# A change to a kernel

A Trainium2 kernel in raw Bass. Each change is traced through the code before it is run; then its result is given, and at the end why.

## The inputs

From the reference program:

~~~python
kernel_name = 'mk_xattn_ffn_d1_seqx_r2_35db0b'
~~~

The reference program's inputs, by name, type and shape:

~~~text
x: float32 [8, 1024, 512]
ctx_1024: float32 [8, 64, 512]
L0_xattn_ln_l_w: float32 [512]
L0_xattn_ln_l_b: float32 [512]
L0_xattn_ln_c_w: float32 [512]
L0_xattn_ln_c_b: float32 [512]
L0_xattn_Wq: float32 [512, 1024]
L0_xattn_Wkv: float32 [512, 2048]
L0_xattn_Wo: float32 [1024, 512]
L0_xattn_bo: float32 [512]
L0_ffn_clip_x: float32 [1]
L0_ffn_clip_down: float32 [1]
L0_ffn_w_gate: float32 [1408, 512]
L0_ffn_w_up: float32 [1408, 512]
L0_ffn_w_down: float32 [512, 1408]
~~~

## The kernel

This version passes the check below. Parts that the changes do not touch are left out, as marked.

~~~python
import numpy as np
import concourse.bass as bass
import concourse.mybir as mybir
from contextlib import ExitStack
fp32 = mybir.dt.float32
fp16 = mybir.dt.float16
bf16 = mybir.dt.bfloat16
i32 = mybir.dt.int32
ALU = mybir.AluOpType
ACT = mybir.ActivationFunctionType
AX = mybir.AxisListType
P = 128
NB, NTOK, D = 8, 1024, 512
SEQ, H, DH = 64, 16, 64
INNER = H * DH
FF = 1408
GT = 512
NG = NB * NTOK // GT
TT = GT // P
DC = D // P
IC = INNER // P
KT = 8
KS = SEQ // KT
FT = FF // P
NCTX = NB * SEQ
# ... lines 26 to 39 left out
PSLOTS = 10
# ... lines 41 to 55 left out
def split_products(nc, out, a_hi, a_lo, b_hi, b_lo, first, last):
    nc.tensor.matmul(out, a_hi, b_hi, start=first, stop=False)
    nc.tensor.matmul(out, a_hi, b_lo, start=False, stop=False)
    return nc.tensor.matmul(out, a_lo, b_hi, start=False, stop=last)
class Counter:
    def __init__(self, eng, sem):
        self.eng, self.sem, self.n = eng, sem, 0
# ... lines 63 to 68 left out
def attention(nc, ctx, sem, keep, vectors, ctx_in, wq, wkv, wo, x_in, w_gate, w_up, w_down, kv_d, fold_d, x1_d, gate_up_q, down_q):
    sb = lambda n, s, d: ctx.enter_context(nc.sbuf_tensor(n, s, d))
    M = sb("M", [P, 2, DC, KT, P], fp16)
    kvb = sb("kvb", [P, 2, 2, IC, SEQ], fp16)
    cT = sb("cT", [P, 2, DC, NCTX], fp16)
    y = sb("y", [P, 2, D], fp32)
    y16 = sb("y16", [P, 2, 2, D], fp16)
    yT = sb("yT", [P, 2, 2, DC, GT], fp16)
    x = sb("x", [P, 4, TT, D], fp32)
    E = sb("E", [P, 2, KT, GT], fp32)
    p16 = sb("p16", [P, PSLOTS, 2, GT], fp16)
    VW = sb("VW", [P, 2, KT, D], fp16)
    esum = sb("esum", [P, GT], fp32)
    rtok = sb("rtok", [P, TT, H], fp32)
    rexp = sb("rexp", [P, TT, H, KS], fp32)
    stage = E[:, 1].rearrange("p t n -> p (t n)").bitcast(fp16).rearrange("p (k a q n) -> p k a q n", k=4, a=2, q=2)
# ... lines 85 to 89 left out
    st1 = sb("st1", [P, TT, 6], fp32)
    raw = sb("ffn_raw", [P, FF], fp32)
    quant = sb("ffn_quant", [P, FF], bf16)
    inv = sb("ffn_row_inv", [P, 2], fp32)
    magic = keep.magic
    cx, cf = E[:, 0, 0:TT], E[:, 0, TT:KT]
# ... lines 96 to 107 stand in the diff
    q_parts_flat = raw[:, 5 * P:6 * P].bitcast(fp16).rearrange("p (a n) -> p a n", a=2)
    bias_rows_sb, bias_sel = rexp[0:H].rearrange("p t h s -> p (t h s)"), esum
    cxs = sb("cx_stats", [P, TT, 6], fp32)
    cmv = sb("cx_mean_var", [P, TT, 2], fp32)
    cr = sb("cx_rstd", [P, 3, TT], fp32)
    cols = sb("vector_cols", [P, 4, DC], fp32)
    ones = sb("ones_row", [P, P], fp32)
    amax = sb("amax", [P, 8], fp32)
    reach = sb("amax_all", [P, 8], fp32)
    SL, SB, SC, WK, WQ, WV, WO = 0, 1, 2, 4, 5, 6, 7
    sc = sb("operand_scales", [P, 2, 8], fp32)
    ccol = sb("context_cols", [P, 2, DC], fp32)
    mcol = sb("key_cols", [P, DC], fp32)
    qb = sb("q_bias", [P, IC], fp32)
    tmp = sb("scale_tmp", [P, 4], fp32)
    wmax = sb("weight_max", [P, 4, DC], fp32)
    misc = ctx.enter_context(nc.psum_tensor("misc", [P, 512], fp32))
    ring = [ctx.enter_context(nc.psum_tensor(f"ring{i}", [P, 512], fp32)) for i in range(4)]
    po = [ctx.enter_context(nc.psum_tensor(f"po{i}", [P, 512], fp32)) for i in range(2)]
    pd = ctx.enter_context(nc.psum_tensor("pd", [P, 512], fp32))
    x_loaded = [sem(f"x_loaded{i}") for i in range(4)]
    x1_stored = [sem(f"x1_stored{i}") for i in range(4)]
    keys_loaded, values_loaded, kv_stored = sem("keys_loaded"), sem("values_loaded"), sem("kv_stored")
    made, ld_vec, ld_c, ld_w, ld_misc = sem("const_made"), sem("ld_vec"), sem("ld_c"), [[sem(f"ld_w{k}_{c}") for c in range(DC)] for k in range(4)], sem("ld_misc")
    const_turned, step, sig = sem("const_turned"), sem("open_step"), sem("clip_exp")
# ... lines 133 to 138 stand in the diff
    qb_ready, qb_split = sem("qb_ready"), sem("qb_split")
    bias_rows, rows_out, bias_all, biases = sem("bias_rows"), sem("rows_out"), sem("bias_all"), sem("biases")
    out_known = sem("out_known")
    fold_spilled, fold_loaded = [sem(f"fold_spilled{k}") for k in range(4)], sem("fold_loaded")
    ln_step, ln_y, y_hi, y_lo = sem("ln_step"), sem("ln_y"), sem("y_hi"), sem("y_lo")
    y_turned = [sem("y_turned0"), sem("y_turned1")]
    scores, capped, floored, exps, sums = sem("scores"), sem("capped"), sem("floored"), sem("exps"), sem("sums")
# ... lines 146 to 149 left out
    m_psum, m_hi, m_lo = sem("m_psum"), sem("m_hi"), sem("m_lo")
# ... lines 151 to 153 left out
    keep.done = dict(scores=scores, m_psum=m_psum, v_psum=v_psum, f_spilled=f_spilled, x1_stored=x1_stored, x1_seen=x1_seen)
    xg = x_in.rearrange("b (j t p) d -> (b j) p t d", j=2, p=P)
    M2 = M[:, :, :, :, :].rearrange("p a c t (w u) -> p a c t w u", w=2)
    fold_units = fold_d.rearrange("a q r t n -> a (q r t) n").rearrange("a (h k p) n -> a k p h n", h=2, p=P)
    last_p16 = yT[:, :, :, :, :].rearrange("p j a c n -> p (j a c n)").rearrange("p (t a n) -> p t a n", t=KT, a=2)
    unit_tiles = lambda u: (2 * u, 2 * u + 1) if u < FT else ()
    unit_size = lambda u: 2 * D if u < FT else FF
    fold_operand = lambda b, kind: kv16[kind][:, 0] if b == 0 else kvb[:, kind]
    scaled_before = lambda u: 2 * min(u, FT) + max(u - FT, 0)
    def probs(g, a, t):
        return last_p16[:, t, a] if g == NG - 1 else p16[:, (KT * g + t) % PSLOTS, a]
# ... lines 165 to 174 left out
    def half_of(kind, a, n):
        return kv16[kind][:, :, a, n, :]
    def pair_product(n):
        return po[n % 2][:].rearrange("p (b s) -> p b s", b=NB)
    def on_sync(sp):
        def load_keys(b):
            wait(sp, m_psum, 8 * b)
# ... lines 182 to 185 left out
        def store_kv(kind):
            sp.wait_ge(kv_hi[kind], IC)
            sp.wait_ge(kv_lo[kind], IC)
            sp.dma_start(kv_d[:, :, kind].rearrange("b p n -> p b n"),
                         kv16[kind].rearrange("p b a c s -> p b (a c s)")).then_inc(kv_stored, 16)
            sp.wait_ge(kv_stored, 16 * kind + 16)
# ... lines 192 to 200 stand in the diff
                sp.dma_start(wq32[:, c], wq_of[:, c]).then_inc(ld_w[1][c], 16)
            for c in range(DC):
                sp.dma_start(wk32[:, c], wkv_of[0][:, c]).then_inc(ld_w[0][c], 16)
            load_x(0)
            load_x(1)
            bo, clip_x, clip_down = vectors[4:7]
# ... lines 207 to 209 left out
            for c in range(DC):
                sp.dma_start(wv32[:, c], wkv_of[1][:, c]).then_inc(ld_w[2][c], 16)
# ... lines 212 to 214 left out
        def turn(g, t):
# ... lines 216 to 218 left out
            sp.dma_start_transpose(yT[:, g % 2, :, :, t * P:(t + 1) * P].rearrange("p a c n -> p (a c) n"),
# ... lines 220 to 228 left out
            wait(sp, outs, 4 * s)
            for k in range(4):
                sp.wait_ge(fold_spilled[k], 32 * b + 32)
            for a in range(2):
                sp.dma_start(VW[:, a], fold_d[a].rearrange("q r t n -> (q r) t n")).then_inc(fold_loaded, 16)
        def load_unit(u):
# ... lines 235 to 240 stand in the diff
                    sp.dma_start(raw[:, k * D:(k + 1) * D], src).then_inc(f_loaded, 16)
            else:
                sp.dma_start(raw[:], w_down.rearrange("(c p) i -> c p i", p=P)[u - FT]).then_inc(f_loaded, 16)
        def spill_unit(u):
            sp.wait_ge(f_rounded, u + 1)
            if u < FT:
                sp.dma_start(gate_up_q.rearrange("(u t p) d -> u p t d", t=2, p=P)[u],
                             quant[:, 0:2 * D].rearrange("p (t d) -> p t d", t=2)).then_inc(f_spilled, 16)
            else:
                sp.dma_start(down_q.rearrange("(c p) i -> c p i", p=P)[u - FT], quant[:]).then_inc(f_spilled, 16)
        def store_x1(g):
# ... lines 252 to 257 stand in the diff
        sp.wait_ge(q_lo, IC)
# ... lines 259 to 264 stand in the diff
            if 1 <= s <= UNITS:
                load_unit(s - 1)
            if s + 1 < NG:
                turn(s + 1, 0)
                turn(s + 1, 1)
            if 4 <= s + 2 < NG:
                load_x(s + 2)
# ... lines 272 to 281 stand in the diff
            if bv is not None:
                load_fold(bv, s)
            if s > 0:
                store_x1(s - 1)
            if bv is not None and bv + 1 < NB:
                load_values(bv + 1)
            if bv is not None and 1 <= bv and bv + 1 < NB:
# ... lines 289 to 291 left out
    def on_gpsimd(pool):
# ... lines 293 to 297 left out
        do(nc.gpsimd.affine_select(out=keep.head_rows[:], in_=keep.head_rows[:], compare_op=ALU.is_ge, fill=0.0,
                                   base=0, pattern=[[1, P]], channel_multiplier=-KS))
        do(nc.gpsimd.affine_select(out=keep.head_rows[:], in_=keep.head_rows[:], compare_op=ALU.is_ge, fill=0.0,
                                   base=KS - 1, pattern=[[-1, P]], channel_multiplier=KS))
# ... lines 302 to 311 left out
        def add_up(g, t):
            pool.wait_ge(exps, 8 * g + t + 1)
            if t == 1:
                wait(pool, dens, g)
                nc.gpsimd.tensor_tensor(esum[:], E[:, g % 2, 0], E[:, g % 2, 1], ALU.add).then_inc(sums, 1)
# ... lines 317 to 322 stand in the diff
        for s in range(NG):
            more = s + 1 < NG
            for t in range(1, KT):
                add_up(s, t)
                if more and t >= 4:
# ... lines 328 to 330 left out
    def on_scalar(act):
        def high_y(g, t):
            act.wait_ge(ln_y, 4 * g + t + 1)
            wait(act, y_turned[t % 2], 32 * g + 16 * (t // 2))
            nc.scalar.activation(y16[:, t % 2, 0], y[:, t % 2], ACT.Copy).then_inc(y_hi, 1)
        def fold_key(b, u):
            act.wait_ge(m_psum, 8 * b + u + 1)
            nc.scalar.activation(M2[:, 0, u // 2, :, u % 2, :], ring[u % 4][:].rearrange("p (t u) -> p t u", t=KT),
                                 ACT.Copy, scale=mcol[:, u // 2:u // 2 + 1]).then_inc(m_hi, 1)
        def fold_value(b, q):
# ... lines 341 to 343 left out
            nc.scalar.activation(stage[:, q // 2, 0, q % 2], ring[q % 4][:], ACT.Copy, scale=VALUE_GAIN).then_inc(v_hi, 1)
        def fold(s, u):
            if keys_folded_in(s) is not None:
                fold_key(keys_folded_in(s), u)
            elif values_folded_in(s) is not None:
                fold_value(values_folded_in(s), u)
        def cap(g, t):
# ... lines 351 to 356 left out
            if t == 0 and g in (0, 2):
                act.wait_ge(biases, g // 2 + 1)
            nc.scalar.activation(E[:, g % 2, t], ring[t % 4][:], ACT.Relu, scale=keep.score_scale[:],
                                 bias=keep.score_bias[:, k:k + 1]).then_inc(capped, 1)
        def floor(g, t):
            act.wait_ge(capped, 8 * g + t + 1)
            nc.scalar.activation(E[:, g % 2, t], E[:, g % 2, t], ACT.Relu, scale=-1.0, bias=keep.bounds[:, 0:1]).then_inc(floored, 1)
        def exp(g, t):
            act.wait_ge(floored, 8 * g + t + 1)
            nc.scalar.activation(E[:, g % 2, t], E[:, g % 2, t], ACT.Exp, bias=keep.bounds[:, 1:2]).then_inc(exps, 1)
# ... lines 367 to 373 stand in the diff
                wait(act, outs, 4 * (g - 1) if t < PSLOTS - KT else 4 * g)
            nc.scalar.activation(probs(g, 0, t), E[:, g % 2, t], ACT.Copy).then_inc(prob_hi, 1)
        def rescale(g):
            act.wait_ge(x_biased, 4 * g + 4)
            if g == 0:
                act.wait_ge(out_known, 1)
            nc.scalar.activation(x[:, g % 4], x[:, g % 4], ACT.Copy, scale=keep.out_unscale[:]).then_inc(x_scaled, 1)
        def scale_unit(u):
            act.wait_ge(f_known, u + 1)
            for k in range(2) if u < FT else range(1):
                part = slice(k * D, (k + 1) * D) if u < FT else slice(0, FF)
                nc.scalar.activation(raw[:, part], raw[:, part], ACT.Identity, scale=inv[:, k:k + 1], bias=magic[:, 0:1]).then_inc(f_scaled, 1)
        def weight_high(kind, chunks):
            for c in chunks:
# ... lines 388 to 396 stand in the diff
            act.wait_ge(kv_ready[kind], n + 1)
            nc.scalar.activation(half_of(kind, 0, n), pair_product(n), ACT.Copy).then_inc(kv_hi[kind], 1)
        def q_high(n):
            if n == 0:
                act.wait_ge(scales, 3)
            act.wait_ge(q_turned, n + 1)
            nc.scalar.activation(keep.wqT16[:, 0, n, :], ring[n % 4][:], ACT.Copy, scale=sc[:, 0, WQ:WQ + 1]).then_inc(q_hi, 1)
        def wo_high():
            act.wait_ge(scales, 5)
            for k in range(DC):
                nc.scalar.activation(keep.wo16[:, 0, 2 * k:2 * k + 2], wo32[:, 2 * k:2 * k + 2], ACT.Copy, scale=sc[:, 0, WO:WO + 1]).then_inc(o_hi, 1)
        act.wait_ge(scales, 1)
        for c in range(DC):
            act.wait_ge(c_turned, c + 1)
            nc.scalar.activation(cT[:, 0, c, :], ring[c][:], ACT.Identity, scale=ccol[:, 0, c:c + 1], bias=ccol[:, 1, c:c + 1]).then_inc(c_hi, 1)
            nc.scalar.activation(cf[:, c], ring[c][:], ACT.Identity, scale=ccol[:, 0, c:c + 1], bias=ccol[:, 1, c:c + 1]).then_inc(c_full, 1)
        weight_high(0, range(DC))
        act.wait_ge(ld_misc, 48)
        nc.scalar.activation(keep.clips[:], keep.clips[:], ACT.Exp, scale=-1.0).then_inc(sig, 1)
        act.wait_ge(magic_set, 2)
        kv_high(0, 0)
        kv_high(0, 1)
        q_high(0)
        q_high(1)
# ... lines 421 to 428 stand in the diff
            more = s + 1 < NG
            for t in range(KT):
                cap(s, t)
                if s > 0 and t < 6:
                    high(s - 1, t + 2)
                floor(s, t)
# ... lines 435 to 447 stand in the diff
                if t == 0 and 1 <= s <= UNITS:
                    scale_unit(s - 1)
                if s == 0 and t == 1:
                    rescale(0)
                if more and t == 1:
# ... lines 453 to 455 left out
        for t in range(2, KT):
            high(NG - 1, t)
    def on_vector(dve):
        def norm_stats(g):
            dve.wait_ge(x_loaded[g % 4], 16 * (g // 4) + 16)
            base = LN_STEPS * g
            for t in range(TT):
                nc.vector.bn_stats(st[:, t, :], x[:, g % 4, t, :]).then_inc(ln_step, 1)
        def norm_aggregates(g):
            base = LN_STEPS * g
            for t in range(TT):
                dve.wait_ge(ln_step, base + t + 1)
                nc.vector.bn_aggr(mv[:, t, :], st[:, t, :]).then_inc(ln_step, 1)
        def norm_rstd(g):
            base = LN_STEPS * g + 2 * TT
            dve.wait_ge(ln_step, base)
            nc.vector.tensor_scalar(rv[:], mv[:, :, 1], 1.0 + EPS, EPS * EPS, ALU.mult, ALU.add).then_inc(ln_step, 1)
            dve.wait_ge(ln_step, base + 1)
            rsqrt(nc, dve, rs[:], rv[:], rt[:], ln_step, base + 1)
            nc.vector.tensor_scalar(rs[:], rs[:], LN_GAIN, None, ALU.mult).then_inc(ln_step, 1)
            dve.wait_ge(ln_step, base + 1 + RSQRT_OPS + 1)
        def norm_rows(g, t):
            wait(dve, y_lo, 4 * g + t - 1)
            nc.vector.tensor_scalar(y[:, t % 2], x[:, g % 4, t], mv[:, t, 0:1], rs[:, t:t + 1], ALU.subtract, ALU.mult).then_inc(ln_y, 1)
        def low_y(g, t):
            dve.wait_ge(y_hi, 4 * g + t + 1)
            nc.vector.tensor_tensor(y16[:, t % 2, 1], y[:, t % 2], y16[:, t % 2, 0], ALU.subtract).then_inc(y_lo, 1)
        def fold_key(b, u):
            dve.wait_ge(m_hi, 8 * b + u + 1)
            nc.vector.scalar_tensor_tensor(M2[:, 1, u // 2, :, u % 2, :], ring[u % 4][:].rearrange("p (t u) -> p t u", t=KT),
                                           mcol[:, u // 2:u // 2 + 1], M2[:, 0, u // 2, :, u % 2, :], ALU.mult, ALU.subtract).then_inc(m_lo, 1)
        def fold_value(b, q):
            dve.wait_ge(v_hi, 8 * b + q + 1)
            nc.vector.scalar_tensor_tensor(stage[:, q // 2, 1, q % 2], ring[q % 4][:], VALUE_GAIN, stage[:, q // 2, 0, q % 2],
                                           ALU.mult, ALU.subtract).then_inc(v_lo, 1)
        def fold(s, u):
            if keys_folded_in(s) is not None:
                fold_key(keys_folded_in(s), u)
            elif values_folded_in(s) is not None:
                fold_value(values_folded_in(s), u)
        def invert(g):
            dve.wait_ge(dens, g + 1)
            nc.vector.reciprocal(rtok[:].rearrange("p t h -> p (t h)"), pd[:, 0:TT * H]).then_inc(rdens, 1)
            dve.wait_ge(rdens, 2 * g + 1)
            nc.vector.tensor_copy(rexp[:], rtok[:].rearrange("p t (h a) -> p t h a", a=1).broadcast_to((P, TT, H, KS))).then_inc(rdens, 1)
        def divide(g, t):
# ... lines 502 to 504 left out
            nc.vector.tensor_tensor(E[:, g % 2, t], E[:, g % 2, t], pd[:], ALU.mult).then_inc(prob, 1)
        def low(g, t):
            dve.wait_ge(prob_hi, 8 * g + t + 1)
            nc.vector.tensor_tensor(probs(g, 1, t), E[:, g % 2, t], probs(g, 0, t), ALU.subtract).then_inc(prob_lo, 1)
        def take(g, t):
# ... lines 510 to 513 left out
            nc.vector.tensor_tensor_reduce(xt, po[t % 2][:], xt, keep.out_scale[:], -3e38,
# ... lines 515 to 536 left out
        def norm(g):
            norm_stats(g)
            norm_aggregates(g)
            norm_rstd(g)
        do = Counter(dve, step)
        spreads = [0]
        def spread(k0, k1):
            for k in range(k1 - k0):
                ins = nc.vector.tensor_scalar(diag[:, k], keep.ident32[:], amax[:, k0 + k:k0 + k + 1], None, ALU.mult)
            ins.then_inc(spread_in, 1)
        def largest(k0, k1):
# ... lines 548 to 550 left out
            do(nc.vector.tensor_reduce(reach[:, k0:k1], misc[:, 0:n * P].rearrange("p (k n) -> p k n", k=n), AX.X, ALU.max))
# ... lines 552 to 558 left out
        def weight_scale(k, w32, loaded):
            for c in range(DC):
                if k != WO or c == 0:
                    dve.wait_ge(loaded[c], 16)
                nc.vector.tensor_reduce(wmax[:, k - WK, c:c + 1], w32[:, c], AX.X, ALU.max, apply_absolute_value=True).then_inc(step, 1)
            do.n += DC
            dve.wait_ge(step, do.n)
            do(nc.vector.tensor_reduce(amax[:, k:k + 1], wmax[:, k - WK], AX.X, ALU.max))
            spread(k, k + 1)
        def weight_known(k):
            largest(k, k + 1)
            operand_scale(k, k + 1, KV_TOP if k in (WK, WV) else OPER_TOP).then_inc(scales, 1)
            dve.wait_ge(scales, {WK: 2, WQ: 3, WV: 4, WO: 5}[k])
        def weight_low(kind, c):
            k = (WK, WV)[kind]
            dve.wait_ge(w_hi[kind], c + 1)
            nc.vector.scalar_tensor_tensor(w16[kind][:, 1, c], (wk32, wv32)[kind][:, c], sc[:, 0, k:k + 1], w16[kind][:, 0, c],
                                           ALU.mult, ALU.subtract).then_inc(w_lo[kind], 1)
        def kv_low(kind, n):
            dve.wait_ge(kv_hi[kind], n + 1)
            nc.vector.tensor_tensor(half_of(kind, 1, n), pair_product(n), half_of(kind, 0, n), ALU.subtract).then_inc(kv_lo[kind], 1)
        def q_low(n):
            dve.wait_ge(q_hi, n + 1)
            nc.vector.scalar_tensor_tensor(keep.wqT16[:, 1, n, :], ring[n % 4][:], sc[:, 0, WQ:WQ + 1], keep.wqT16[:, 0, n, :],
                                           ALU.mult, ALU.subtract).then_inc(q_lo, 1)
        def wo_low(k):
            dve.wait_ge(o_hi, k + 1)
            nc.vector.scalar_tensor_tensor(keep.wo16[:, 1, 2 * k:2 * k + 2], wo32[:, 2 * k:2 * k + 2], sc[:, 0, WO:WO + 1],
                                           keep.wo16[:, 0, 2 * k:2 * k + 2], ALU.mult, ALU.subtract).then_inc(o_lo, 1)
        def vectors_known():
# ... lines 589 to 593 left out
            do(nc.vector.tensor_reduce(keep.own_row[:], keep.ident32[:].rearrange("p (h s) -> p s h", s=KS), AX.X, ALU.add))
            dve.wait_ge(const_turned, 2)
            do(nc.vector.tensor_scalar(keep.head_cols[:], misc[:, 4 * DC:4 * DC + H], 1.0 / PROB_GAIN, None, ALU.mult))
            do(nc.vector.tensor_copy(cols[:].rearrange("p k c -> p (k c)"), misc[:, 0:4 * DC]))
            do(nc.vector.tensor_reduce(amax[:, 0:4], cols[:], AX.X, ALU.max, apply_absolute_value=True))
            spread(0, 4)
            largest(0, 4)
            do(nc.vector.tensor_tensor(reach[:, SC:SC + 1], reach[:, SC:SC + 1], reach[:, SC + 1:SC + 2], ALU.add))
            do(nc.vector.tensor_scalar(reach[:, SC:SC + 1], reach[:, SC:SC + 1], LN_REACH, None, ALU.mult))
            do(operand_scale(SL, SC + 1, OPER_TOP))
            do(nc.vector.tensor_scalar(mcol[:], cols[:, 0, :], sc[:, 0, SL:SL + 1], KEY_GAIN * 2.0 ** -OPER_TOP, ALU.mult, ALU.mult))
# ... lines 605 to 611 stand in the diff
                do(nc.vector.bn_aggr(cmv[:, t, :], cxs[:, t, :]))
            do(nc.vector.tensor_scalar(cr[:, 2], cmv[:, :, 1], EPS, None, ALU.add))
            rsqrt(nc, dve, cr[:, 0], cr[:, 2], cr[:, 1], step, do.n)
            do.n += RSQRT_OPS
            for t in range(TT):
                nc.vector.tensor_scalar(cx[:, t, :], cx[:, t, :], cmv[:, t, 0:1], cr[:, 0, t:t + 1], ALU.subtract, ALU.mult).then_inc(c_centred, 1)
        def split_q_bias():
            dve.wait_ge(qb_ready, 1)
            do(nc.vector.tensor_scalar(tmp[:, 0:1], sc[:, 0, WQ:WQ + 1], sc[:, 0, SB:SB + 1], Q_BIAS_GAIN, ALU.mult, ALU.mult))
            do(nc.vector.tensor_scalar(qb[:], pd[:, 0:IC], tmp[:, 0:1], None, ALU.mult))
            rows = (slice(0, 64), slice(64, 128))
            at = (slice(0, IC * H, H + 1), slice(IC, IC * H, H + 1))
            for h in range(2):
                do(nc.vector.tensor_copy(q_parts_flat[rows[h], 0, at[h]], qb[rows[h], :]))
                nc.vector.tensor_tensor(q_parts_flat[rows[h], 1, at[h]], qb[rows[h], :], q_parts_flat[rows[h], 0, at[h]],
                                        ALU.subtract).then_inc(qb_split, 1)
# ... lines 628 to 634 left out
        def bias_rows_out(k):
            dve.wait_ge(bias_rows, k + 1)
            at = slice(0, SEQ) if k == 0 else slice(SEQ, NCTX)
            nc.vector.tensor_copy(bias_rows_sb[:, at], misc[0:H, at]).then_inc(rows_out, 1)
        def score_biases(k):
            dve.wait_ge(bias_all, k + 1)
# ... lines 641 to 647 stand in the diff
        def output_scales():
            do(nc.vector.tensor_tensor(tmp[:, 3:4], sc[:, 1, WO:WO + 1], sc[:, 1, SC:SC + 1], ALU.mult))
            do(nc.vector.tensor_scalar(keep.out_scale[:], tmp[:, 3:4], sc[:, 1, WV:WV + 1], 1.0 / (PROB_GAIN * CTX_GAIN * VALUE_GAIN),
                                       ALU.mult, ALU.mult))
            nc.vector.reciprocal(keep.out_unscale[:], keep.out_scale[:]).then_inc(out_known, 1)
            dve.wait_ge(sig, 1)
# ... lines 654 to 658 left out
        weight_scale(WK, wk32, ld_w[0])
        norm_stats(0)
        weight_known(WK)
        for c in range(DC):
            dve.wait_ge(c_full, c + 1)
            nc.vector.tensor_tensor(cT[:, 1, c, :], cf[:, c], cT[:, 0, c, :], ALU.subtract).then_inc(c_lo, 1)
        for c in range(DC):
            weight_low(0, c)
        weight_scale(WQ, wq32, ld_w[1])
# ... lines 668 to 689 stand in the diff
            if u == 3:
# ... lines 691 to 701 stand in the diff
            ahead = s + 2 < NG
            for t in range(KT):
                if s > 0 and t < 6:
                    divide(s - 1, t + 2)
                if s > 0 and t < 7:
                    low(s - 1, t + 1)
                if more and t % 2 == 0:
                    norm_rows(s + 1, t // 2)
# ... lines 710 to 733 stand in the diff
            if s > 0:
                take(s - 1, 0)
# ... lines 736 to 744 stand in the diff
                if s > 0:
# ... lines 746 to 752 stand in the diff
                for u in FOLD_AFTER[2]:
                    fold(s, u)
                divide(s, 0)
                if s > 0:
                    take(s - 1, 3)
# ... lines 758 to 765 left out
        for t in range(2, KT):
# ... lines 767 to 770 left out
        low(last, KT - 1)
# ... lines 772 to 777 left out
    def on_tensor(pe):
        def ring_free(s, t):
            if s == 0:
                pe.wait_ge(m_lo, 4 + t + 1)
            elif keys_folded_in(s - 1) is not None:
                pe.wait_ge(m_lo, 8 * keys_folded_in(s - 1) + 4 + t + 1)
            elif values_folded_in(s - 1) is not None:
# ... lines 785 to 787 left out
        def score(g, t):
# ... lines 789 to 796 left out
            for c in range(DC):
                ins = split_products(nc, ring[t % 4][:], M[:, 0, c, t], M[:, 1, c, t], yT[:, g % 2, 0, c], yT[:, g % 2, 1, c],
                                     c == 0, c == DC - 1)
            ins.then_inc(scores, 1)
        def denominators(g):
            pe.wait_ge(sums, 7 * g + 7)
            wait(pe, prob, 8 * g)
            for t in range(TT):
                ins = nc.tensor.matmul(pd[:, t * H:(t + 1) * H], esum[:, t * P:(t + 1) * P], keep.head_cols[:], start=True, stop=True)
            ins.then_inc(dens, 1)
        def turn_back(g):
            pe.wait_ge(rdens, 2 * g + 2)
            for t in range(TT):
                ins = nc.tensor.transpose(pd[:, t * P:(t + 1) * P], rexp[:, t].rearrange("p h s -> p (h s)"), keep.ident32[:])
            ins.then_inc(rden_turned, 1)
        def fold_keys(b, c):
            u = 2 * c
            kb = fold_operand(b, 0)
# ... lines 815 to 818 left out
            elif b == 0:
                pe.wait_ge(kv_lo[0], IC)
                pe.wait_ge(q_lo, IC)
            else:
                pe.wait_ge(capped, 8 * (2 * b - 1) + 4 + u + 2)
            w = slice(c * P, (c + 1) * P)
            for q in range(IC):
# ... lines 826 to 834 stand in the diff
        def fold_values(b, k):
            u = 2 * k
            vb = fold_operand(b, 1)
            if k == 0 and b > 0:
                pe.wait_ge(values_loaded, 16 * b)
            if k == 0 and b == 0:
                pe.wait_ge(kv_lo[1], IC)
# ... lines 842 to 846 left out
            for n, (i, j) in enumerate(SPLITS):
                for h in range(2):
                    at = slice(64 * h, 64 * h + 64)
                    for half in range(2):
                        q = u + half
                        ins = nc.tensor.matmul(ring[(u + h) % 4][64 * half:64 * half + 64, :], vb[at, i, q, :],
                                               keep.wo16[at, j, q], start=(n == 0), stop=(n == 2), tile_position=(64 * h, 64 * half))
                    if n == 2:
                        ins.then_inc(v_psum, 1)
        def fold(s, u):
# ... lines 857 to 860 left out
            elif values_folded_in(s) is not None:
                fold_values(values_folded_in(s), u // 2)
        def output(g, t, between):
            if t == 0:
                pe.wait_ge(fold_loaded, 32 * (g // 2 + 1))
            if g == 0 and t < 2:
                pe.wait_ge(kv_lo[1], IC)
            wait(pe, outs_taken, 4 * g + t - 1)
            w = slice(t * P, (t + 1) * P)
            for k in range(KT):
                if t == 0:
                    pe.wait_ge(prob_lo, 8 * g + k + 1)
                ins = split_products(nc, po[t % 2][:], probs(g, 0, k)[:, w], probs(g, 1, k)[:, w], VW[:, 0, k], VW[:, 1, k],
                                     k == 0, k == KT - 1)
                if k == 1 and t in (1, 2):
                    between(t - 1)
            ins.then_inc(outs, 1)
        spreads = [0]
        def spread(n):
            spreads[0] += 1
            pe.wait_ge(spread_in, spreads[0])
            for k in range(n):
                ins = nc.tensor.matmul(misc[:, k * P:(k + 1) * P], ones[:], diag[:, k], start=True, stop=True)
            ins.then_inc(spread_out, 1)
# ... lines 885 to 897 stand in the diff
            for c in range(DC):
                ins = nc.tensor.matmul(pd[:, n:n + 1], wq32[:, c, n * P:(n + 1) * P], cols[:, 1, c:c + 1], start=(c == 0), stop=(c == DC - 1))
            if n == IC - 1:
                ins.then_inc(qb_ready, 1)
        def bias_product(k):
            b0, b1 = (0, 1) if k == 0 else (1, NB)
            for n in range(IC):
                for m, (i, j) in enumerate(SPLITS):
                    ins = nc.tensor.matmul(misc[0:H, SEQ * b0:SEQ * b1], q_parts_flat[:, i, n * H:(n + 1) * H], kv16[0][:, b0:b1, j, n, :],
                                           start=(n == 0 and m == 0), stop=(n == IC - 1 and m == 2))
            ins.then_inc(bias_rows, 1)
        def bias_expand(k):
            pe.wait_ge(rows_out, k + 1)
            at = slice(0, SEQ) if k == 0 else slice(SEQ, NCTX)
            nc.tensor.matmul(misc[:, at], keep.head_rows[:], bias_rows_sb[:, at], start=True, stop=True).then_inc(bias_all, 1)
        def turn_q(n):
# ... lines 914 to 917 left out
            for c in range(DC):
                ins = nc.tensor.transpose(ring[n % 4][:, c * P:(c + 1) * P], wq32[:, c, n * P:(n + 1) * P], keep.ident32[:])
            ins.then_inc(q_turned, 1)
        pe.wait_ge(made, 5)
        nc.tensor.transpose(misc[:, 4 * DC:4 * DC + H], keep.head_rows[:], keep.ident32[0:H, 0:H]).then_inc(const_turned, 1)
        pe.wait_ge(ld_vec, 64)
        nc.tensor.transpose(misc[:, 0:4 * DC], vec_rows, keep.ident32[0:4 * DC, 0:4 * DC]).then_inc(const_turned, 1)
        spread(4)
        for c in range(DC):
            pe.wait_ge(ld_w[1][c], 16)
        for n in range(4):
            project_bias(n)
        for t in range(TT):
            pe.wait_ge(c_centred, t + 1)
            for c in range(DC):
                ins = nc.tensor.transpose(ring[c][:, t * P:(t + 1) * P], cx[:, t, c * P:(c + 1) * P], keep.ident32[:])
# ... lines 934 to 936 left out
        spread(1)
        for n in range(5, IC):
            project_bias(n)
        product(0, 0)
        product(0, 1)
        turn_q(0)
        turn_q(1)
        spread(1)
# ... lines 945 to 950 stand in the diff
        bias_product(0)
        for c in range(2, 3):
            fold_keys(0, c)
        bias_expand(0)
        for c in range(3, DC):
            fold_keys(0, c)
        for s in range(NG):
# ... lines 958 to 988 stand in the diff
            output(NG - 1, t, lambda k: None)
    return on_sync, on_gpsimd, on_scalar, on_vector, on_tensor
def ffn(nc, ctx, sem, keep, gate_up_q, down_q, x1_d, h_d, out):
    sb = lambda n, s, d: ctx.enter_context(nc.sbuf_tensor(n, s, d))
    w = keep.w
# ... lines 994 to 1044 left out
    def fetch(sp):
        sp.wait_ge(done["f_spilled"], 16 * FT)
        sp.wait_ge(done["m_psum"], 8 * NB)
        sp.wait_ge(done["v_psum"], 8 * NB)
        for k in range(2):
            sp.dma_start_transpose((wg, wu)[k], gate_up_q[k * FF:(k + 1) * FF]).then_inc(w_turned[k], 16)
        sp.wait_ge(done["scores"], KT * NG)
# ... lines 1052 to 1054 left out
    def range_of_rows(dve, first, last):
        c = Counter(dve, step)
        c.n = do[0]
        part = slice(first, last)
# ... lines 1059 to 1238 left out
    def on_tensor(pe):
        def up(g, i):
            n = FT * g + i
            at = slice(i * P, (i + 1) * P)
            if i == 0 and g == 0:
                pe.wait_ge(x_kept0, TT)
            elif i == 0:
# ... lines 1246 to 1249 left out
            for c in range(DC):
                ins = nc.tensor.matmul(pg[n % 4][:], wg[:, c, at], xqT[:, g % 2, c], start=(c == 0), stop=(c == DC - 1))
# ... lines 1252 to 1255 left out
            for c in range(DC):
                ins = nc.tensor.matmul(pu[n % 4][:], wu[:, c, at], xqT[:, g % 2, c], start=(c == 0), stop=(c == DC - 1))
# ... lines 1258 to 1285 left out
def program(nc, x, ctx_in, ln_l_w, ln_l_b, ln_c_w, ln_c_b, wq, wkv, wo, bo, clip_x, clip_down, w_gate, w_up, w_down, out):
    with ExitStack() as ctx:
# ... lines 1288 to 1290 left out
        keep.head_cols = sb("head_cols", [P, H], fp32)
        keep.head_rows = sb("head_rows", [H, P], fp32)
        keep.own_row = sb("own_row", [P, KS], fp32)
# ... lines 1294 to 1296 left out
        keep.score_bias = sb("score_bias", [P, NCTX // KS], fp32)
# ... lines 1298 to 1311 left out
        keep.wqT16 = halves[:, 0:2 * IC * D].rearrange("p (a c n) -> p a c n", a=2, c=IC)
        keep.wo16 = halves[:, 2 * IC * D:4 * IC * D].rearrange("p (a c n) -> p a c n", a=2, c=IC)
        gate_up_q = nc.dram_tensor("gate_up_quant", [2 * FF, D], bf16).ap()
        down_q = nc.dram_tensor("down_quant", [D, FF], bf16).ap()
        kv_d = nc.dram_tensor("kv_parts", [NB, P, 2, 2 * IC * SEQ], fp16).ap()
        fold_d = nc.dram_tensor("value_fold", [2, IC, 16, KT, D], fp16).ap()
        x1_d = nc.dram_tensor("x1_rows_d", [NG, P, TT, D], fp32).ap()
        h_d = nc.dram_tensor("hidden", [NG, P, FT, GT], fp32).ap()
        with ExitStack() as signals:
            sem = lambda n: signals.enter_context(nc.semaphore(n))
            with ExitStack() as mem:
                first = attention(nc, mem, sem, keep, (ln_l_w, ln_l_b, ln_c_w, ln_c_b, bo, clip_x, clip_down), ctx_in, wq, wkv, wo, x, w_gate, w_up, w_down, kv_d, fold_d, x1_d, gate_up_q, down_q)
# ... lines 1324 to 1350 left out
def kernel(**inputs):
# ... lines 1352 to 1357 left out
    for name in _INS:
        a = _np.ascontiguousarray(inputs[name])
        arrays[f"in_{name}_dram"] = a
        args.append(nc.dram_tensor(f"in_{name}_dram", a.shape, _mybir.dt.from_np(a.dtype), kind="ExternalInput").ap())
    for i, (shape, dtype) in enumerate(_OUTS):
        dt = _mybir.dt.from_np(_np.dtype(dtype))
        args.append(nc.dram_tensor(f"out_{i}_dram", shape, dt, kind="ExternalOutput").ap())
# ... lines 1365 to 1368 left out
~~~

## The check

Each version is built for the chip and then run in the instruction-level simulator with its race detector on. The run must end, and the outputs must be finite and agree with the reference within bounds. A version can fail by a data race, a semaphore race, a deadlock, NaN or inf, wrong values, a read of memory that it has not written, or a refusal by the build. The simulator fills memory that was never written with NaN and refuses most reads of bytes that still belong to an earlier tile. The race detector takes semaphore waits and drains, with what follows from them, as order. Queue order serves between TensorE's matmuls and transposes, except in the row-tile case below; on another engine it does not order a compute instruction's write after an earlier compute instruction's read, whatever the distance. It also counts as data races, when nothing orders them, two engines on one PSUM bank and 32-partition quadrant, reads included; two matmuls from different row tiles of one tiling mode into one bank and quadrant; and two Pool instructions in which different Q7 cores both read or both write the same 16 partitions, the cores being counted from each operand's start partition. A wait on an engine's compute instruction covers its earlier compute instructions. Most reads of SBUF or PSUM bytes last written under another tensor's name are refused, padding included.

## Change 1, to the kernel above

~~~diff
--- before.py
+++ after.py
@@ -96,12 +96,13 @@
     wide = lambda half: half.rearrange("p (c n) -> p c n", c=DC)
     wk32 = wide(M[:, :, :, :, :].rearrange("p a c t u -> p (a c t u)").bitcast(fp32))
     wq32 = wide(x[:, 2:4].rearrange("p g t d -> p (g t d)"))
-    wv32, wo32 = wide(E[:, 1].rearrange("p t n -> p (t n)")), E[:, 1]
+    wv32, wo32 = wide(E[:, 1].rearrange("p t n -> p (t n)")), E[:, 0]
     halves16 = lambda flat: flat.rearrange("p (a c n) -> p a c n", a=2, c=DC)
     parts16 = lambda flat: flat.rearrange("p (b a c s) -> p b a c s", b=NB, a=2, c=IC)
     vw_flat = VW[:, :, :, :].rearrange("p a t n -> p (a t n)")
     p_flat = p16[:, :, :, :].rearrange("p k a n -> p (k a n)")[:, 0:2 * DC * INNER]
-    w16 = [halves16(vw_flat), halves16(p_flat)]
+    w16 = [halves16(vw_flat), halves16(M[:, :, :, :, :].rearrange("p a c t u -> p (a c t u)"))]
+    cTv = yT[:, 1]
     kv16 = [parts16(p_flat), parts16(vw_flat)]
     diag = raw[:, 0:4 * P].rearrange("p (k n) -> p k n", k=4)
     vec_rows = raw[0:4 * DC, 4 * P:5 * P]
@@ -133,6 +134,7 @@
     c_centred, c_turned, c_hi, c_full, c_lo = sem("c_centred"), sem("c_turned"), sem("c_hi"), sem("c_full"), sem("c_lo")
     w_hi, w_lo = [sem("wk_hi"), sem("wv_hi")], [sem("wk_lo"), sem("wv_lo")]
     kv_ready, kv_hi, kv_lo = [sem("k_ready"), sem("v_ready")], [sem("k_hi"), sem("v_hi16")], [sem("k_lo"), sem("v_lo16")]
+    c_ordered = sem("c_ordered")
     q_turned, q_hi, q_lo = sem("q_turned"), sem("q_hi"), sem("q_lo")
     o_hi, o_lo = sem("wo_hi"), sem("wo_lo")
     spread_in, spread_out, scales = sem("spread_in"), sem("spread_out"), sem("scales")
@@ -192,9 +194,7 @@
         def load_opening():
             for k, v in enumerate(vectors[0:4]):
                 sp.dma_start(vec_rows[DC * k:DC * k + DC, :], v.rearrange("(c p) -> c p", p=P)).then_inc(ld_vec, 16)
-            for b in range(NB):
-                at = slice(SEQ * (b % 2), SEQ * (b % 2) + SEQ)
-                sp.dma_start(cx[at, b // 2], ctx_in[b].rearrange("(t s) d -> s t d", s=KS)).then_inc(ld_c, 16)
+            sp.dma_start(cx, ctx_in.rearrange("b s d -> (b s) d").rearrange("(t p) d -> p t d", p=P)).then_inc(ld_c, 16)
             wkv_of = wkv.rearrange("(c p) (k n) -> k p c n", p=P, k=2)
             wq_of = wq.rearrange("(c p) n -> p c n", p=P)
             for c in range(DC):
@@ -235,6 +235,7 @@
             wait(sp, f_rounded, u)
             if u == 0:
                 sp.wait_ge(out_known, 1)
+                sp.wait_ge(biases, 2)
             if u < FT:
                 for k, n in enumerate(unit_tiles(u)):
                     src = (w_gate, w_up)[n // FT].rearrange("(t p) d -> t p d", p=P)[n % FT]
@@ -252,6 +253,8 @@
             sp.wait_ge(x1_seen, g + 1)
             sp.dma_start(x1_d[g], x[:, g % 4]).then_inc(x1_stored[g % 4], 16)
         load_opening()
+        sp.wait_ge(c_lo, DC)
+        sp.dma_start(wo32, wo.rearrange("(c p) n -> p c n", p=P)).then_inc(ld_w[3][0], 16)
         for t in range(TT):
             turn(0, t)
         store_kv(0)
@@ -259,6 +262,7 @@
         for g in range(2, 4):
             load_x(g)
         load_keys(1)
+        store_kv(1)
         for s in range(STEPS):
             if 1 < s <= UNITS + 1:
                 spill_unit(s - 2)
@@ -272,10 +276,6 @@
             if s + 1 < NG:
                 turn(s + 1, 2)
                 turn(s + 1, 3)
-            if s == 0:
-                sp.wait_ge(w_lo[1], DC)
-                sp.dma_start(wo32, wo.rearrange("(c p) n -> p c n", p=P)).then_inc(ld_w[3][0], 16)
-                store_kv(1)
             bv = values_folded_in(s)
             if bv is not None:
                 spill_fold(bv)
@@ -317,6 +317,11 @@
             else:
                 pool.wait_ge(sums, 7 * g + t - 1)
                 nc.gpsimd.tensor_tensor(esum[:], esum[:], E[:, g % 2, t], ALU.add).then_inc(sums, 1)
+        pool.wait_ge(c_lo, DC)
+        for a in range(2):
+            for c in range(DC):
+                nc.gpsimd.tensor_copy(cTv[:, a, c].rearrange("p (b s t) -> p b s t", b=NB, s=KS),
+                                      cT[:, a, c].rearrange("p (b t s) -> p b s t", b=NB, s=KS)).then_inc(c_ordered, 1)
         pool.wait_ge(ld_misc, 48)
         for t in range(TT):
             bias(0, t)
@@ -367,7 +372,8 @@
         def high(g, t):
             act.wait_ge(prob, 8 * g + t + 1)
             if g == 0 and t == 0:
-                act.wait_ge(kv_ready[1], IC)
+                act.wait_ge(bias_rows, 2)
+                act.wait_ge(kv_stored, 16)
             if g == NG - 1:
                 act.wait_ge(scores, KT * NG)
             else:
@@ -388,9 +394,7 @@
                 if c == 0:
                     act.wait_ge(scales, (2, 4)[kind])
                 if c == 0 and kind == 1:
-                    act.wait_ge(m_psum, 8)
-                    act.wait_ge(bias_rows, 2)
-                    act.wait_ge(kv_stored, 16)
+                    act.wait_ge(w_lo[0], DC)
                 nc.scalar.activation(w16[kind][:, 0, c], (wk32, wv32)[kind][:, c], ACT.Copy,
                                      scale=sc[:, 0, (WK, WV)[kind]:(WK, WV)[kind] + 1]).then_inc(w_hi[kind], 1)
         def kv_high(kind, n):
@@ -421,8 +425,14 @@
         for n in range(2, IC):
             kv_high(0, n)
             q_high(n)
-            if 3 <= n < 7:
-                high_y(0, n - 3)
+            if n >= 4:
+                weight_high(1, (n - 4,))
+        for n in range(IC):
+            kv_high(1, n)
+            if n < 4:
+                high_y(0, n)
+            if n == 3:
+                wo_high()
         for u in range(8):
             fold_key(0, u)
         for s in range(NG):
@@ -435,13 +445,6 @@
                 if more and t % 2 == 1:
                     high_y(s + 1, t // 2)
                 exp(s, t)
-                if s == 0 and t >= 4:
-                    weight_high(1, (t - 4,))
-            if s == 0:
-                for n in range(IC):
-                    kv_high(1, n)
-                    if n == 4:
-                        wo_high()
             for t in range(TT):
                 for u in FOLD_AFTER[t]:
                     fold(s, u)
@@ -605,7 +608,7 @@
             nc.vector.tensor_scalar(ccol[:].rearrange("p k c -> p (k c)"), cols[:, 2:4, :].rearrange("p k c -> p (k c)"), sc[:, 0, SC:SC + 1],
                                     CTX_GAIN, ALU.mult, ALU.mult).then_inc(scales, 1)
         def context_norm():
-            dve.wait_ge(ld_c, 16 * NB)
+            dve.wait_ge(ld_c, 16)
             for t in range(TT):
                 do(nc.vector.bn_stats(cxs[:, t, :], cx[:, t, :]))
             for t in range(TT):
@@ -641,7 +644,7 @@
             b0, b1 = (0, 1) if k == 0 else (1, NB)
             at, to = slice(SEQ * b0, SEQ * b1), slice(KT * b0, KT * b1)
             do(nc.vector.tensor_tensor(bias_sel[:, at].rearrange("p (b t s) -> p b t s", t=KT, s=KS),
-                                       misc[:, at].rearrange("p (b s t) -> p b t s", t=KT, s=KS),
+                                       misc[:, at].rearrange("p (b t s) -> p b t s", t=KT, s=KS),
                                        keep.own_row[:].rearrange("p (a c s) -> p a c s", a=1, c=1).broadcast_to((P, b1 - b0, KT, KS)), ALU.mult))
             do(nc.vector.tensor_reduce(keep.score_bias[:, to], bias_sel[:, at].rearrange("p (n s) -> p n s", s=KS), AX.X, ALU.add))
             nc.vector.tensor_scalar(keep.score_bias[:, to], keep.score_bias[:, to], tmp[:, 2:3], CLIP, ALU.mult, ALU.add).then_inc(biases, 1)
@@ -668,22 +671,43 @@
         kv_low(0, 0)
         kv_low(0, 1)
         weight_known(WQ)
-        norm_aggregates(0)
         q_low(0)
         q_low(1)
         kv_low(0, 2)
         q_low(2)
+        weight_scale(WV, wv32, ld_w[2])
+        kv_low(0, 3)
+        q_low(3)
+        weight_known(WV)
+        kv_low(0, 4)
+        q_low(4)
+        norm_aggregates(0)
+        kv_low(0, 5)
+        q_low(5)
         norm_rstd(0)
-        norm_rows(0, 0)
-        for n in range(3, IC):
+        for n in range(6, IC):
             kv_low(0, n)
             q_low(n)
-            if n < 7:
-                low_y(0, n - 3)
+        norm_rows(0, 0)
+        norm_rows(0, 1)
+        for c in range(DC):
+            weight_low(1, c)
+        kv_low(1, 0)
+        weight_scale(WO, wo32.rearrange("p (c k) n -> p c (k n)", c=DC), ld_w[3])
+        kv_low(1, 1)
+        kv_low(1, 2)
+        low_y(0, 0)
+        norm_rows(0, 2)
+        weight_known(WO)
+        for n in range(3, IC):
+            kv_low(1, n)
             if n < 6:
-                norm_rows(0, n - 2)
-            if n == 6:
-                split_q_bias()
+                low_y(0, n - 2)
+            if n == 3:
+                norm_rows(0, 3)
+            if n >= 4:
+                wo_low(n - 4)
+        split_q_bias()
         score_scales()
         for u in range(8):
             fold_key(0, u)
@@ -691,11 +715,8 @@
                 bias_rows_out(0)
             if u == 5:
                 score_biases(0)
-        weight_scale(WV, wv32, ld_w[2])
-        bias_rows_out(1)
         norm_stats(1)
         norm_aggregates(1)
-        score_biases(1)
         norm_rstd(1)
         for s in range(NG):
             more = s + 1 < NG
@@ -710,24 +731,10 @@
                 if more and t % 2 == 1:
                     low_y(s + 1, t // 2)
                 if s == 0 and t == 1:
-                    weight_known(WV)
-                if s == 0 and t >= 4:
-                    weight_low(1, t - 4)
+                    bias_rows_out(1)
+                if s == 0 and t == 3:
+                    score_biases(1)
             if s == 0:
-                for n in range(IC):
-                    kv_low(1, n)
-                    if n == 0:
-                        invert(0)
-                    if n == 1:
-                        norm_stats(2)
-                        norm_aggregates(2)
-                    if n == 2:
-                        norm_rstd(2)
-                    if n == 3:
-                        weight_scale(WO, wo32.rearrange("p (c k) n -> p c (k n)", c=DC), ld_w[3])
-                        weight_known(WO)
-                    if n >= 4:
-                        wo_low(n - 4)
                 output_scales()
             if 1 <= s <= UNITS:
                 unit_range(s - 1)
@@ -736,9 +743,8 @@
             if more:
                 for u in FOLD_AFTER[0]:
                     fold(s, u)
-            if s > 0:
-                invert(s)
-            if ahead and s > 0:
+            invert(s)
+            if ahead:
                 norm_stats(s + 2)
                 norm_aggregates(s + 2)
             if more:
@@ -746,7 +752,7 @@
                     take(s - 1, 1)
                 for u in FOLD_AFTER[1]:
                     fold(s, u)
-                if ahead and s > 0:
+                if ahead:
                     norm_rstd(s + 2)
                 if s > 0:
                     take(s - 1, 2)
@@ -826,9 +832,9 @@
                 for n, (i, j) in enumerate(SPLITS):
                     for h in range(2):
                         at = slice(64 * h, 64 * h + 64)
-                        out = ring[(u + h) % 4][:].rearrange("p (t q s) -> p q s t", t=KT, q=IC)[:, q]
+                        out = ring[(u + h) % 4][:].rearrange("p (t q s) -> p t q s", t=KT, q=IC)[:, :, q, :]
                         ins = nc.tensor.matmul(out, keep.wqT16[at, i, q, w],
-                                               kb[at, j, q, :].rearrange("p (s t) -> p s t", t=KT),
+                                               kb[at, j, q, :].rearrange("p (t s) -> p t s", t=KT),
                                                start=(n == 0), stop=(n == 2), tile_position=(64 * h, 0))
                         if q == IC - 1 and n == 2:
                             ins.then_inc(m_psum, 1)
@@ -885,13 +891,17 @@
         def product(kind, n):
             if n >= 2:
                 pe.wait_ge(kv_lo[kind], n - 1)
+            elif kind == 1:
+                pe.wait_ge(kv_lo[0], IC - 1 + n)
+            if n == 0 and kind == 1:
+                pe.wait_ge(c_ordered, 2 * DC)
             w = slice(n * P, (n + 1) * P)
             for c in range(DC):
                 if n == 0:
                     pe.wait_ge(c_lo, c + 1)
                     pe.wait_ge(w_hi[kind], c + 1)
                     pe.wait_ge(w_lo[kind], c + 1)
-                ins = split_products(nc, po[n % 2][:], w16[kind][:, 0, c, w], w16[kind][:, 1, c, w], cT[:, 0, c, :], cT[:, 1, c, :],
+                ins = split_products(nc, po[n % 2][:], w16[kind][:, 0, c, w], w16[kind][:, 1, c, w], (cT, cTv)[kind][:, 0, c, :], (cT, cTv)[kind][:, 1, c, :],
                                      c == 0, c == DC - 1)
             ins.then_inc(kv_ready[kind], 1)
         def project_bias(n):
@@ -945,6 +955,12 @@
         for n in range(2, IC):
             product(0, n)
             turn_q(n)
+            if n == 4:
+                spread(1)
+        for n in range(IC):
+            product(1, n)
+            if n == 2:
+                spread(1)
         for c in range(2):
             fold_keys(0, c)
         pe.wait_ge(qb_split, 2)
@@ -958,31 +974,21 @@
             more = s + 1 < NG
             for t in range(KT):
                 score(s, t)
-                if s == 0 and t == 0:
+                if s == 0 and t == 1:
                     pe.wait_ge(biases, 1)
                     bias_product(1)
-                if s == 0 and t == 2:
+                if s == 0 and t == 4:
                     bias_expand(1)
-                if s == 0 and t == 4:
-                    pe.wait_ge(biases, 2)
-                    spread(1)
             def between(k):
                 if k == 0:
                     denominators(s)
                 else:
                     turn_back(s)
-            if s == 0:
-                for n in range(IC):
-                    product(1, n)
-                    if n == 1:
-                        between(0)
-                    if n == 3:
-                        between(1)
-                    if n == 4:
-                        spread(1)
             for t in range(TT):
                 if s > 0:
                     output(s - 1, t, between)
+                elif t in (1, 2):
+                    between(t - 1)
                 for u in FOLD_AFTER[t]:
                     fold(s, u)
         for t in range(TT):
~~~

### Trace

1. Hunks in order.
 - Aliases: `wo32` moves from `E[:,1]` to `E[:,0]` (over `cx`, `cf`). `w16[1]` moves from `p16` to `M` (over `wk32`). `cTv` is new, in `yT[:,1]`.
 - `c_ordered` is a new semaphore.
 - The context load becomes one DMA, columns `(b t s)` instead of `(b s t)`.
 - `load_unit(0)` also waits `biases` 2.
 - SP loads `wo32` after `c_lo`; `store_kv(1)` leaves step 0 for the opening.
 - Pool copies `cT` into `cTv`.
 - ACT: `high(0,0)` waits `bias_rows` 2 and `kv_stored` 16; `weight_high(1)`, `kv_high(1)` and `wo_high` move to the opening.
 - DVE: `ld_c` count 16; `misc` view `(b t s)`; WV/WO work moves to the opening; `bias_rows_out(1)` and `score_biases(1)` move into step 0 at t = 1 and t = 3; `invert(0)` and norm 2 take the common path.
 - PE: new fold views; `product(1,n)` in the opening on `cTv`; `bias_product(1)` after score 1, `bias_expand(1)` after score 4; `between` at t = 1, 2 of step 0.

2. Column order. Row `b*64 + t*8 + s` lands in column `(b t s)`. Keys keep it: `fold_keys` reads `"p (t s) -> p t s"` and writes `[:, :, q, :]` of `(t q s)`, both 8 by 8. `score_biases` reads `misc` as `(b t s)` against `own_row` over s. Values need `(b s t)`, which the Pool copy produces, operands `[128,8,8,8]` in SBUF. Orders agree.

3. `cTv` accesses. Pool waits `c_lo` 4; each `c_lo` follows `c_full`, which ACT issues after `c_hi`, so both halves are written. Eight copies each raise `c_ordered`, and `product(1,0)` waits 2*DC = 8. Does `turn(1,0)` overwrite `yT[:,1]` too soon? Its own waits are left out, but `y16` for group 1 comes from `low_y(1,0)`, on DVE after `kv_low(1,7)`, which needs `kv_ready[1]` 8. If the transpose waits for that source, it is ordered.

4. `wo32` over `cx`/`cf`. SP waits `c_lo` 4. The last `c_lo` reads `cf`, after ACT read the ring that PE filled from `cx`. The later write to `E[:,0]` is `cap(0,0)`, which waits `biases` 1; `score_biases(0)` follows `wo_low(0..3)` on DVE (n = 4..7), and those follow `wo_high`. Closed.

5. `w16[1]` over `wk32`. `weight_high(1,(0,))` waits `w_lo[0]` 4 and `scales` 4; the first covers every `wk32` read. `fold_key(0,0)` rewrites `M` after `m_psum` 1, behind `product(1,7)` on PE, which waited for `w_lo[1]`. `kv16[1]` replaces `w16[0]` in `VW` only after `kv_ready[1]` 1, which is after `product(0,7)`. `kv16[0]` remains in `p16` until `high(0,0)`, whose `bias_rows` 2 covers PE reads and whose `kv_stored` 16 covers the store; SP waits 16 before starting the second store.

6. Opening counts.
 - Bank `po[0]` holds `product(0,6)`; `product(1,0)` waits `kv_lo[0]` 7. `po[1]` waits 8. n = 2 waits `kv_lo[1]` 1.
 - Spread for WV: PE after `turn_q(4)`, needing `kv_lo[0]` 3; DVE has passed `kv_low(0,3)` before `weight_known(WV)`. ACT waits `scales` 4 only after `q_high(4)`.
 - Spread for WO: after `product(1,2)`, which needs `kv_lo[1]` 1, and DVE has issued `weight_scale(WO)` after `kv_low(1,0)`.
 - `high_y(0,2)` needs `ln_y` 3 and `y_turned[0]` 16; DVE does `kv_low(1,2)`, `low_y(0,0)`, `norm_rows(0,2)` first. `norm_rows(0,3)` needs `y_lo` 2, from `low_y(0,1)` just before it at n = 3. `wo_low(0)` at n = 4 needs `o_hi` 1, from ACT at n = 3. No cycle.

7. `mv` reuse on DVE. `norm_aggregates(1)` rewrites `mv` after `norm_rows(0,3)` read it; DVE order alone does not order that. `low_y(0,3)` waits `y_hi` 4, which ACT raised after `ln_y` 4. Closed.

8. Step 0 bias work and its scratch. `bias_rows_sb, bias_sel = rexp[0:H]..., esum`: the scratch of `score_biases` is `esum`. For k = 1, `at` is columns 64..511; the first op writes `bias_sel[:, at]` and the reduce reads it. Pool also writes all of `esum`:
 `nc.gpsimd.tensor_tensor(esum[:], E[:, g % 2, 0], E[:, g % 2, 1], ALU.add)`.
 Is the Pool write ordered after DVE's use?

9. Pool's side at g = 0, t = 1: `pool.wait_ge(exps, 2)`; `wait(pool, dens, g)` has target 0. `exps` 2 is `exp(0,1)`. ACT before it issues `cap(0,0)` (`biases` 1 only), `cap(0,1)`, the floors and `high_y(1,0)`, which waits `ln_y` 5, raised by `norm_rows(1,0)`.

10. In the old code that chain closed the question: `score_biases(1)` stood before the step loop on DVE, so `norm_rows(1,0)` at t = 0 came after it and `ln_y` 5 covered it. In the new code DVE runs `norm_rows(1,0)` at t = 0, `low_y(1,0)` and `bias_rows_out(1)` at t = 1, `norm_rows(1,1)` at t = 2, and `low_y(1,1)` then `score_biases(1)` at t = 3. `ln_y` 5 now precedes the scratch use and covers nothing of it.

11. Can another edge serve? `biases` 2 is waited for by `load_unit(0)` in step 1 and by `cap(2,0)`, both later; PE's old wait for `biases` 2 at t = 4 is gone. `high(0,0)` waits `bias_rows` 2, which is only the product and comes after exp 1. The omitted head of `cap` and body of `bias` served the old order as well, where the `ln_y` chain sufficed; no printed line there mentions `biases` 2 for group 0.

12. The reverse direction: does DVE wait for Pool? `score_biases(1)` waits `bias_all` 2, from `bias_expand(1)` after `score(0,4)`, behind `rows_out` 2. `low_y(1,1)` waits `y_hi` 6, raised by ACT at t = 3. That chain places DVE after `exp(0,2)` on ACT, yet never after `sums`. So DVE's write and read of `esum[:,64:512]` fall after `exps` 2, in the same stretch as Pool's `add_up(0,1)` and its running sums, unordered both ways.

13. Remaining places. `rexp`: `bias_rows_out(1)` writes it, `bias_expand(1)` reads it, and `invert(0)` writes it after `dens` 1, behind that matmul on PE. `misc`: `bias_product(1)` waits `biases` 1, `bias_expand(1)` waits `rows_out` 2. `between(0)` waits `sums` 7 and `turn_back(0)` waits `rdens` 2, which `invert(0)` gives before DVE reaches `FOLD_AFTER[1]`. `raw` is covered by `biases` 2. These close.

14. Weighing. One fault stands: the late `score_biases(1)` uses `esum` while Pool accumulates group 0 there. It is unordered on every schedule, and the detector meets it in step 0, before wrong denominators or biases could reach an output. The forecast is a data race in SBUF between DVE and Pool on `esum`.

Verdict before the run: it fails with a data race (chance of passing: 5 in 100).

### Result

The version failed with a data race.

~~~text
RaceCondition: Single-core race (core 0)
WRITE(esum) without proper synchronization with prior op WRITE(esum) which is Pool instruction #27, but this WRITE is only synchronized with Pool instructions through #20.
Prior Instruction I-854 :  PL TensorTensor wait:S[sums]>=2 out=[dt.float32@esum_set:[[512, 128], [1, 512]]] in=[dt.float32@esum_set:[[512, 128], [1, 512]], dt.float32@E_set+1536:[[8192, 128], [1, 512]]] op=AluOpType.add  update:S[sums]++1
Current Instruction I-4510 : DVE TensorTensor wait:S[bias_all]>=2 out=[dt.float32@esum_set+64:[[512, 128], [1, 448]]] in=[dt.float32@misc_set+64:[[512, 128], [1, 448]], dt.float32@own_row_set:[[8, 128], [0, 7], [0, 8], [1, 8]]] op=AluOpType.mult  update:S[open_step]++1
~~~

## Trying a fix

Steps 8 to 12 found this fault. The prior write, I-854 with `sums` 2, is Pool's `add_up(0, 3)`; I-4510 with `bias_all` 2 is the first op of `score_biases(1)` on `bias_sel`. Pool #27 and #20 are its instruction counts. Pool must wait `biases` 2 before its first `esum` write.

~~~diff
--- before.py
+++ after.py
@@ -314,4 +314,6 @@
             if t == 1:
                 wait(pool, dens, g)
+                if g == 0:
+                    pool.wait_ge(biases, 2)
                 nc.gpsimd.tensor_tensor(esum[:], E[:, g % 2, 0], E[:, g % 2, 1], ALU.add).then_inc(sums, 1)
             else:
~~~

`biases` 2 comes from the last op of `score_biases(1)`, after its write and reduce of `esum`; later Pool sums follow the first. The new risk is a cycle. `biases` 2 needs `bias_all` 2, hence `score(0, 4)`, ACT's group 0 work and DVE's norm of group 1; no printed wait there needs `sums`, and `denominators(0)` comes after `bias_expand(1)`. Left-out waits and a hidden second race remain, but a pass is likely. Chance of passing: 85 in 100.

The patched version passed the check.

The pass confirms that the wait orders Pool's first adds after the scratch use without a deadlock; the patched version was not run on a chip. It cures the fault and keeps every move of the change. It gives up the overlap of `add_up(0,1)` to `add_up(0,4)` with the late bias work.

## Why change 1 failed

The rule is the Trainium skill's, from its architecture overview: engines run independently, and unsynchronised access to the same memory is a real hazard. Before the change, `ln_y` 5 followed `score_biases(1)` and reached Pool through `high_y(1,0)` and `exp(0,1)`, so the scratch was finished with. On a chip DVE could overwrite partial sums, or Pool could spoil the biases (not run).

The trace in hindsight. The forecast was right, and steps 10 and 12 decided it. Step 12 goes a little too far when it calls all of Pool's running sums unordered: `high_y(1,2)` on ACT waits `ln_y` 7, which `norm_rows(1,2)` raises after `score_biases(1)`, and it precedes `exp(0,5)`, so the adds from `add_up(0,5)` on come after the scratch use. Step 11 rested partly on the left-out head of `cap` and body of `bias`, and step 3 on the left-out waits of `turn`. The failing run settles the first doubt: the DVE write was not ordered with Pool's prior write. The patched version, which differs from the failing one only in Pool's wait, shows that no other fault in the change stops the simulator check.

To carry over. When a block that borrows a buffer as scratch is moved later on its engine, find the semaphore chain that kept the buffer's owner on another engine away, and check that its increment still comes after the scratch's last use, or that another chain orders the two uses.
